# A change to a kernel

A Trainium2 kernel in Tile for eight cores. Each change is traced through the code before it is run; then its result is given, and at the end why.

## The inputs

From the reference program:

~~~python
kernel_name = 'mk_seq_postln_d1_jaxref_r8_3d1109'
~~~

The reference program's inputs, by name, type and shape, before any split over the cores:

~~~text
L0_attn_x: bfloat16 [4, 256, 256]
L0_attn_w_in: bfloat16 [1280, 256]
L0_attn_w_out: bfloat16 [256, 256]
L0_ffn_gate_w: bfloat16 [64, 256]
L0_ffn_experts_w1: bfloat16 [64, 176, 256]
L0_ffn_experts_w2: bfloat16 [64, 256, 176]
L0_ffn_shared_gate_up: bfloat16 [704, 256]
L0_ffn_shared_down: bfloat16 [256, 352]
~~~

## The kernel

This version passes the check below. Parts that the changes do not touch are left out, as marked.

~~~python
import numpy as np
import ml_dtypes
import concourse.bass as bass
from concourse import mybir
DT = mybir.dt
BF = DT.bfloat16
F32 = DT.float32
I32 = DT.int32
ALU = mybir.AluOpType
ACTF = mybir.ActivationFunctionType
ET = mybir.EngineType
GROUPS = [list(range(8))]
D = 256
T = 128
NE = 64
EI = 176
IA = 112
IB = 64
NJ = 11
NP = 4
CAP = 32
LIM = CAP
RMS_EPS = 1.1920928955078125e-07
LN_EPS = 1e-05
C_ID = 0
C_BLK = 384
C_TRI = 392
C_IOTA = 520
C_ONE = 1032
C_END = 1033
def input_shard_spec():
    return {"L0_attn_x": (("core_b", "hbm"), None, None)}
def _constants():
    bf = ml_dtypes.bfloat16
    identz = np.zeros((128, 384), np.float32)
    identz[:, 128:256] = np.eye(128)
    blk = np.kron(np.eye(8), np.full((16, 1), 1.0 / 16.0)).astype(np.float32)
    tri = np.triu(np.ones((128, 128), np.float32), 1) - 256.0 * np.eye(128, dtype=np.float32)
    slot = np.arange(CAP, dtype=np.float32)
    iota = np.repeat(np.where(slot < LIM, slot - 256.0, 256.0), 16)[None, :].repeat(128, 0)
    one = np.ones((128, 1), np.float32)
    return np.concatenate([identz, blk, tri, iota, one], axis=1).astype(bf)
def kernel(tc, ins, outs):
    nc = tc.nc
    V, S, G, PE, SP = nc.vector, nc.scalar, nc.gpsimd, nc.tensor, nc.sync
# ... lines 46 to 57 left out
    ) as wk, tc.psum_pool(name="ps", bufs=1) as ps, tc.manual_schedule():
        def st(shape, dtype, name):
            return sb.tile(shape, dtype, name=name)
        BUFS = {"t": 2, "p": 3, "m": 1, "f": 2}
        def pt(tag, name, dtype=F32):
            n = 1024 if dtype is BF else 512
            return ps.tile([128, n], dtype, name=name, tag=tag, bufs=BUFS[tag])
# ... lines 65 to 74 left out
        xg = st([128, 2, 8, 32], BF, "xg")
        ys = st([128, 8, 32], BF, "ys")
        yg = st([128, 8, 32], BF, "yg")
        ds0 = [st([128, 8, 2, CAP], BF, f"ds0{l}") for l in range(2)]
        dr0 = [st([128, 8, 2, CAP], BF, f"dr0{l}") for l in range(2)]
        ds_ = [None] + [st([128, 8, 2, 64], BF, f"ds{p}") for p in range(1, NP)]
        dr = [None] + [st([128, 8, 2, 2, CAP], BF, f"dr{p}") for p in range(1, NP)]
        es = [st([128, 2, 2, D], BF, f"es{p}") for p in range(NP)]
        er = [st([128, 2, 2, D], BF, f"er{p}") for p in range(NP)]
        fb = st([128, D], BF, "fb")
        fin = st([128, 8, D], BF, "fin")
        ident = cst[:, 128:256]
        ident_lo = cst[:, 128:384]
        ident_hi = cst[:, 0:256]
        blk = cst[:, C_BLK : C_BLK + 8]
        tri = cst[:, C_TRI : C_TRI + 128]
        iota = cst[:, C_IOTA : C_IOTA + 512].rearrange("p (s e) -> p s e", e=16)
        ones = cst[:, C_ONE : C_ONE + 1]
        two = st([128, 1], F32, "two")
        V.memset(two[:], 2.0)
        wz = st([128, 128], BF, "wz")
        V.memset(wz[:], 0.0)
        lneps = st([128, 1], F32, "lneps")
        V.memset(lneps[:], LN_EPS)
        junk = st([128, 1], F32, "junk")
        ind = st([128, 256], BF, "ind")
        extra = st([128, D], BF, "extra")
        G.memset(ind[:], 0.0)
        negm = st([128, 128], BF, "negm")
        G.memset(negm[:], -1.0 / D)
        G.memset(dnn[:, :, 352:384], 0.0)
        guT = st([128, 2, 736], BF, "guT")
        G.memset(guT[:, :, 704:736], 0.0)
        G.memset(ind[:].rearrange("p (c t) -> p c t", t=64)[:, :, 0:1], 1.0)
        pid_v = V.partition_id()
        half_v = pid_v // 4
        win_v = win_d.rearrange("(m c) d -> c m d", c=128)
        def load_win(eng, g):
            eng.dma_start(out=winn[:, 2 * g : 2 * g + 2], in_=win_v[:, 2 * g : 2 * g + 2])
        SP.dma_start(out=xn[:], in_=x_d[0].rearrange("(b t) d -> t b d", b=2))
        S.activation(out=junk[:], in_=two[:], func=ACTF.Sigmoid)
        S.dma_start(out=cst[:, 0:C_TRI], in_=consts[:, 0:C_TRI])
        load_win(SP, 0)
        load_win(S, 3)
        load_win(SP, 1)
        load_win(S, 2)
        load_win(SP, 4)
        S.dma_start(out=cst[:, C_TRI:], in_=consts[:, C_TRI:])
        SP.dma_start(out=gaten[:], in_=gate_d[:, :])
        SP.dma_start(out=woutn[:], in_=wout_d.rearrange("(m c) d -> c m d", c=128))
        SP.dma_start(out=gun[:], in_=gu_d.rearrange("(c p) d -> p c d", p=88))
        pid_s = SP.partition_id()
        SP.dma_start(
            out=w1n[:],
            in_=w1_d[bass.ds(pid_s * 8, 8)]
            .rearrange("e i h -> (e i) h")
            .rearrange("(j p) h -> p j h", p=128),
        )
        SP.dma_start(out=dnn[:, :, 0:352], in_=dn_d.rearrange("(m h) s -> h m s", m=2))
        shared = [xg[:], yg[:]] + [fin[32 * q : 32 * q + 32] for q in range(4)] + [t[:] for t in dr0 + dr[1:]] + [t[:] for t in er]
        with tc.collective(replica_groups=GROUPS, shared_outs=shared, sems=16) as cc:
            slot = [0]
            def send(dst, src, **pattern):
                k = slot[0]
                slot[0] += 1
                inc = cc.remote_dma_broadcast_einops(
                    dst, src, remote_sem=cc.sems[k], **pattern
                )
                cc.wait_inc(cc.sems[k], inc, acquire=[dst])
            def evac(eng, dst, src):
                if eng is S:
                    S.copy(out=dst, in_=src)
                else:
                    eng.tensor_copy(out=dst, in_=src)
            def transposes(t_, blocks, base=0):
                off = base
                for b in blocks:
                    r, c = b.shape
                    PE.transpose(t_[0:c, off : off + r], b, ident[0:r, 0:r])
                    off += r
            warm = pt("f", "warm")
            def keep_warm(n, reps=1, dst=None):
                for _ in range(reps):
                    PE.matmul(
                        (dst or warm)[:, 0 : 128 * n],
                        wz[:],
                        wz[:].unsqueeze(1).broadcast_to([128, n, 128]),
                        start=True,
                        stop=True,
                    )
# ... lines 165 to 169 left out
            def win_transpose(g, tag):
                tw = pt(tag, f"tw{g}", BF)
                transposes(
                    tw,
                    [
                        winn[:, 2 * g + mh, kk * 128 : (kk + 1) * 128]
                        for mh in range(2)
                        for kk in range(2)
                    ],
                )
                return tw
            def win_evac(g, tw):
                V.tensor_copy(
                    out=winT[:, g].rearrange("p k c -> p (k c)"),
                    in_=tw[:, bass.ds(half_v * 256, 256)],
                )
            def win_select(g):
                V.tensor_copy(
                    out=wsel[:, g],
                    in_=winn[:]
                    .rearrange("p m d -> p (m d)")[:, bass.ds(half_v * 256 + 512 * g, 256)],
                )
            def sel_transpose(g, tag):
                tw = pt(tag, f"tw{g}", BF)
                transposes(tw, [wsel[:, g, kk * 128 : (kk + 1) * 128] for kk in range(2)])
                return tw
            def sel_evac(eng, g, tw):
                evac(eng, winT[:, g].rearrange("p k c -> p (k c)"), tw[:, 0:256])
            def project(dst, g):
                for kk in range(2):
                    PE.matmul(dst, winT[:, g, kk, :], xT[:, kk, :], start=kk == 0, stop=kk == 1)
            psq = pt("p", "psq")[:, 0:256]
            psa = pt("p", "psa")[:, 0:256]
            pkv = pt("p", "pkv")
            psk, psv = pkv[:, 0:256], pkv[:, 256:512]
            tpx = pt("t", "tpx", BF)
            transposes(
                tpx, [xn[:, tb, kk * 128 : (kk + 1) * 128] for kk in range(2) for tb in range(2)]
            )
            V.tensor_copy(out=xT[:].rearrange("p k t -> p (k t)"), in_=tpx[:, 0:512])
            twq = win_transpose(0, "f")
            twa = win_transpose(3, "t")
            win_evac(0, twq)
            win_evac(3, twa)
            win_select(1)
            win_select(2)
            win_select(4)
            project(psq, 0)
            project(psa, 3)
            twk = sel_transpose(1, "f")
            twv = sel_transpose(2, "t")
            twg = sel_transpose(4, "m")
            G.tensor_copy(
                out=xs[:].rearrange("p k s j -> p k j s"),
                in_=xT[:].rearrange("p k (j s) -> p k j s", s=8),
            )
            sq = st([128, 256], BF, "sq")
            S.activation(out=sq[:], in_=psq, func=ACTF.Square)
            sg = st([128, 256], F32, "sg")
            S.activation(out=sg[:], in_=psa, func=ACTF.Sigmoid, bias=two[:])
            sel_evac(V, 1, twk)
            sel_evac(V, 2, twv)
            sel_evac(S, 4, twg)
            pms = pt("f", "pms")
            for tb in range(2):
                PE.matmul(
                    pms[:, tb * 8 : tb * 8 + 8],
                    sq[:, tb * 128 : (tb + 1) * 128],
                    blk,
                    start=True,
                    stop=True,
                )
            psg = pt("t", "psg")[:, 0:256]
            project(psk, 1)
            project(psv, 2)
            project(psg, 4)
            th = st([128, 256], F32, "th")
            S.activation(out=th[:], in_=psk, func=ACTF.Tanh)
            gt = st([128, 256], F32, "gt")
            S.activation(out=gt[:], in_=psg, func=ACTF.Sigmoid)
            nw = [st([128, 16], F32, f"nw{i}") for i in range(6)]
            msx, na, nb, y0, yb1, yb2 = (t[:] for t in nw)
            V.tensor_scalar(out=msx, in0=pms[:, 0:16], scalar1=RMS_EPS, scalar2=None, op0=ALU.add)
            def newton(y, ynew):
                G.tensor_tensor(out=nb, in0=y, in1=y, op=ALU.mult)
                G.tensor_tensor(out=nb, in0=nb, in1=msx, op=ALU.mult)
                G.tensor_scalar(
                    out=nb, in0=nb, scalar1=-0.5, scalar2=1.5, op0=ALU.mult, op1=ALU.add
                )
                G.tensor_tensor(out=ynew, in0=nb, in1=y, op=ALU.mult)
            ac = st([128, 256], F32, "ac")
            V.tensor_scalar(
                out=ac[:], in0=sg[:], scalar1=0.6, scalar2=0.9995, op0=ALU.max, op1=ALU.min
            )
            V.tensor_scalar(
                out=na.bitcast(I32),
                in0=msx.bitcast(I32),
                scalar1=1,
                scalar2=None,
                op0=ALU.logical_shift_right,
            )
            V.tensor_scalar(
                out=y0.bitcast(I32),
                in0=na.bitcast(I32),
                scalar1=-1.0,
                scalar2=float(0x5F3759DF),
                op0=ALU.mult,
                op1=ALU.add,
            )
            send(xg[:], xs[:], rearrange="R p k S j -> S p k R j")
            newton(y0, yb1)
            newton(yb1, yb2)
            pfx = st([128, 256], F32, "pfx")
            u6 = st([128, 256], F32, "u6")
            ug = st([128, 256], F32, "ug")
            mem = st([128, 256], F32, "mem")
            qa = st([128, 256], F32, "qa")
            qg = st([128, 256], F32, "qg")
            bn = st([128, 256], F32, "bn")
            y1 = st([128, 256], F32, "y1")
            rsb = st([128, 16, 16], BF, "rsb")
            V.tensor_tensor_scan(
                out=pfx[:], data0=ind[:], data1=ac[:], initial=0.0, op0=ALU.max, op1=ALU.mult
            )
            u6_i = V.scalar_tensor_tensor(
                out=u6[:], in0=th[:], scalar=1.0e6, in1=psv, op0=ALU.mult, op1=ALU.mult
            )
            V.tensor_mul(out=qa[:], in0=psq, in1=gt[:])
            V.scalar_tensor_tensor(
                out=ug[:], in0=pfx[:], scalar=1.0e-6, in1=u6[:], op0=ALU.min, op1=ALU.mult
            )
            V.scalar_tensor_tensor(
                out=bn[:], in0=gt[:], scalar=1.0, in1=psv, op0=ALU.subtract, op1=ALU.mult
            )
            V.tensor_tensor_scan(
                out=mem[:], data0=ac[:], data1=ug[:], initial=0.0, op0=ALU.mult, op1=ALU.add
            )
            def load_w2(q, after):
                d_ = SP.dma_start(
                    out=w2n[:, 4 * q : 4 * q + 4].rearrange("p e j i -> p e (j i)"),
                    in_=w2_d[bass.ds(pid_s * 8 + 4 * q, 4)].rearrange(
                        "e (p j) i -> p e (j i)", j=2
                    ),
                )
                tc.add_manual_dep(
                    d_.ins,
                    after.ins.name,
                    mybir.DependencyInfo(
                        mybir.DependencyClass.Sync, mybir.DependencyReason.DATA
                    ),
                    reason="bulk load queued after an exchange",
                )
            load_w2(0, u6_i)
            woutT = st([128, 2, D], BF, "woutT")
            gateT = st([128, 2, NE], BF, "gateT")
            dnT = st([128, 3, D], BF, "dnT")
            w1T = st([128, 2, NJ * 128], BF, "w1T")
            w2A = st([IA, 8, D], BF, "w2A")
            w2B = st([128, NP, D], BF, "w2B")
            def fill_wout(eng):
                t_ = pt("f", "fwo", BF)
                transposes(
                    t_, [woutn[:, m, kk * 128 : (kk + 1) * 128] for kk in range(2) for m in range(2)]
                )
                evac(eng, woutT[:].rearrange("p k d -> p (k d)"), t_[:, 0:512])
            def fill_gate(eng):
                t_ = pt("m", "fga", BF)
                transposes(t_, [gaten[:, kk * 128 : (kk + 1) * 128] for kk in range(2)])
                for kk in range(2):
                    evac(
                        eng,
                        gateT[:, kk].rearrange("q (p s l) -> q p s l", p=NP, s=8),
                        t_[:, kk * NE : (kk + 1) * NE].rearrange(
                            "q (s p l) -> q p s l", s=8, p=NP
                        ),
                    )
            def fill_gu(kk, eng, tag):
                t_ = pt(tag, "fgu", BF)
                transposes(t_, [gun[:, c, kk * 128 : (kk + 1) * 128] for c in range(8)])
                evac(eng, guT[:, kk, 0:704], t_[:, 0:704])
            def fill_dn_pe(tag):
                w2t["dn"] = t_ = pt(tag, "fdn", BF)
                transposes(
                    t_, [dnn[:, m, c * 128 : (c + 1) * 128] for c in range(3) for m in range(2)]
                )
            def fill_dn_evac(eng):
                evac(eng, dnT[:].rearrange("p c d -> p (c d)"), w2t["dn"][:, 0:768])
            def w1_blocks(n):
                return list(range(2 * n, min(NJ, 2 * n + 2)))
            def fill_w1_pe(n, tag):
                t_ = w2t["w1", n] = pt(tag, "fw1", BF)
                transposes(
                    t_,
                    [w1n[:, j, kk * 128 : (kk + 1) * 128] for kk in range(2) for j in w1_blocks(n)],
                )
            def fill_w1_evac(n, eng):
                w = len(w1_blocks(n)) * 128
                evac(
                    eng,
                    w1T[:, :, 256 * n : 256 * n + w],
                    w2t["w1", n][:, 0 : 2 * w].rearrange("p (k c) -> p k c", k=2),
                )
            def fill_w1(n, eng, tag):
                fill_w1_pe(n, tag)
                fill_w1_evac(n, eng)
            w2t = {}
            def fill_w2_pe(p, tag):
                t_ = w2t[p] = pt(tag, "fw2", BF)
                transposes(
                    t_, [w2n[:, 2 * p + l, j, 0:IA] for l in range(2) for j in range(2)]
                )
                for l in range(2):
                    for j in range(2):
                        PE.transpose(
                            t_[l * 64 : (l + 1) * 64, 512 + j * 128 : 640 + j * 128],
                            w2n[:, 2 * p + l, j, IA:EI],
                            ident,
                        )
            def fill_w2_evac(p, eng):
                evac(
                    eng,
                    w2A[:, 2 * p : 2 * p + 2].rearrange("i e d -> i (e d)"),
                    w2t[p][0:IA, 0:512],
                )
                evac(eng, w2B[:, p], w2t[p][:, 512:768])
            fill_wout(S)
            fill_gate(S)
            fill_gu(0, S, "t")
            pgm = pt("t", "pgm")
            for kk in range(2):
                PE.matmul(
                    pgm[:, 0:NE], negm[:], gateT[:, kk, :], start=kk == 0, stop=kk == 1
                )
            gm = st([128, NE], BF, "gm")
            S.copy(out=gm[:], in_=pgm[:, 0:NE])
            S.copy(out=rsb[:], in_=yb2.unsqueeze(2).broadcast_to([128, 16, 16]))
            fill_gu(1, S, "f")
            prs = pt("m", "prs")
            for tb in range(2):
                PE.matmul(
                    prs[:, tb * 128 : (tb + 1) * 128],
                    rsb[:, tb * 8 : tb * 8 + 8].rearrange("p h c -> p (h c)"),
                    ident,
                    start=True,
                    stop=True,
                )
            fill_w1(0, S, "t")
            fill_w1(1, S, "f")
            V.tensor_mul(out=qg[:], in0=prs[:, 0:256], in1=qa[:])
            V.tensor_mul(out=y1[:], in0=qg[:], in1=mem[:])
            last_y = V.tensor_sub(
                out=ys[:].rearrange("p s j -> p j s"),
                in0=y1[:].rearrange("p (j s) -> p j s", s=8),
                in1=bn[:].rearrange("p (j s) -> p j s", s=8),
            )
            send(yg[:], ys[:], rearrange="R p S j -> S p R j")
            load_w2(1, last_y)
            fill_w1(2, V, "t")
            fill_w1(3, V, "f")
            r1 = pt("p", "r1")
            r1t = pt("m", "r1t")
            for kk in range(2):
                PE.matmul(
                    r1[:, 0:D],
                    xg[:, kk, 0:4, :].rearrange("p b j -> p (b j)"),
                    ident_hi if kk else ident_lo,
                    start=kk == 0,
                    stop=False,
                )
            fill_w1(4, V, "t")
            fill_w1(5, V, "f")
            fill_w2_pe(0, "f")
            S.activation(out=junk[:], in_=two[:], func=ACTF.Sqrt)
            for hh in range(2):
                PE.matmul(
                    r1[:, 0:D],
                    yg[:, 4 * hh : 4 * hh + 4, :].rearrange("p b j -> p (b j)"),
                    woutT[:, hh, :],
                    start=False,
                    stop=hh == 1,
                )
            for dh in range(2):
                dst = r1t[:, dh * 128 : (dh + 1) * 128]
                PE.matmul(
                    dst,
                    ident,
                    xg[:, dh, 0:4, :].rearrange("p b j -> p (b j)"),
                    start=True,
                    stop=False,
                )
                for hh in range(2):
                    PE.matmul(
                        dst,
                        woutT[:, hh, dh * 128 : (dh + 1) * 128],
                        yg[:, 4 * hh : 4 * hh + 4, :].rearrange("p b j -> p (b j)"),
                        start=False,
                        stop=hh == 1,
                    )
            r1tb = st([128, 2, T], BF, "r1tb")
            S.copy(out=r1tb[:].rearrange("p k t -> p (k t)"), in_=r1t[:, 0:256])
            fill_dn_pe("t")
            def moments(src, tagname):
                stt = wk.tile([128, 6], F32, name="st" + tagname)
                V.bn_stats(out=stt[:], in_=src)
                mv = wk.tile([128, 2], F32, name="mv" + tagname)
                V.bn_aggr(out=mv[:], in_=stt[:])
                sd = wk.tile([128, 1], F32, name="sd" + tagname)
                S.activation(out=sd[:], in_=mv[:, 1:2], func=ACTF.Sqrt, bias=lneps[:])
                return mv, sd
            def inv_std(sd, tagname):
                rstd = wk.tile([128, 1], F32, name="rstd" + tagname)
                V.reciprocal(out=rstd[:], in_=sd[:])
                return rstd
            def normalize(dst, src, mv, rstd):
                V.tensor_scalar(
                    out=dst,
                    in0=src,
                    scalar1=mv[:, 0:1],
                    scalar2=rstd[:],
                    op0=ALU.subtract,
                    op1=ALU.mult,
                )
            mva, sda = moments(r1[:, 0:D], "a")
            fill_w2_evac(0, V)
            lg = pt("m", "lg")
            for kk in range(2):
                PE.matmul(
                    lg[:, 0:NE], r1tb[:, kk, :], gateT[:, kk, :], start=kk == 0, stop=False
                )
                PE.matmul(lg[:, 0:NE], r1tb[:, kk, :], gm[:], start=False, stop=kk == 1)
            fill_w2_pe(1, "f")
            top = st([128, 8], F32, "top")
            V.max(out=top[:], in_=lg[:, 0:NE])
            mask = st([128, NE], BF, "mask")
            V.tensor_scalar(
                out=mask[:], in0=lg[:, 0:NE], scalar1=top[:, 5:6], scalar2=None, op0=ALU.is_ge
            )
            rstda = inv_std(sda, "a")
            x1 = st([128, D], BF, "x1")
            normalize(x1[:], r1[:, 0:D], mva, rstda)
            fill_dn_evac(S)
            ppos = pt("t", "ppos")
            PE.matmul(ppos[:, 0:NE], tri, mask[:], start=True, stop=True)
            fill_w2_pe(2, "p")
            fill_w2_evac(1, S)
            fill_w2_evac(2, S)
            posm = st([128, NE], BF, "posm")
            V.tensor_copy(out=posm[:], in_=ppos[:, 0:NE])
            x1T = st([128, 2, T], BF, "x1T")
            def gate_up(dst, h):
                for c in range(3):
                    for kk in range(2):
                        PE.matmul(
                            dst[:, c * T : (c + 1) * T],
                            guT[:, kk, h * 352 + c * 128 : h * 352 + (c + 1) * 128],
                            x1T[:, kk, :],
                            start=kk == 0,
                            stop=kk == 1,
                        )
            oh = [st([128, CAP, 16], BF, f"oh{p}") for p in range(NP)]
            def onehot(p):
                V.tensor_tensor(
                    out=oh[p][:],
                    in0=posm[:, p * 16 : (p + 1) * 16].unsqueeze(1).broadcast_to([128, CAP, 16]),
                    in1=iota,
                    op=ALU.is_equal,
                )
            ovg = st([128, NE], BF, "ovg")
            G.tensor_scalar(
                out=ovg[:], in0=posm[:], scalar1=float(LIM - 256), scalar2=None, op0=ALU.is_ge
            )
            ovm = st([128, NE], BF, "ovm")
            G.tensor_tensor(out=ovm[:], in0=ovg[:], in1=mask[:], op=ALU.mult)
            ovi = st([1, 1], I32, "ovi")
            ovs = st([1, 1], F32, "ovs")
            def gather(p, kk, eng):
                pg = pt("p", f"pg{p}{kk}")
                PE.matmul(
                    pg[:],
                    x1[:, kk * 128 : (kk + 1) * 128],
                    oh[p][:].rearrange("t s e -> t e s"),
                    start=True,
                    stop=True,
                )
                evac(eng, ds_[p][:, :, kk, :], pg[:].rearrange("q (s c) -> q s c", s=8))
            def gather0(l, kk, eng):
                pg = pt("p", f"pg0{l}{kk}")
                PE.matmul(
                    pg[:, 0:256],
                    x1[:, kk * 128 : (kk + 1) * 128],
                    oh[0][:].rearrange("t s (r l) -> t l r s", l=2)[:, l],
                    start=True,
                    stop=True,
                )
                evac(
                    eng, ds0[l][:, :, kk, :], pg[:, 0:256].rearrange("q (r s) -> q r s", r=8)
                )
            def dispatch(p):
                send(
                    dr[p][:].rearrange("q r k l s -> q r (k l s)"),
                    ds_[p][:].rearrange("q s k c -> q s (k c)"),
                    rearrange="R q S c -> S q R c",
                )
            def dispatch_one(p, l):
                send(
                    dr0[l][:].rearrange("q r k s -> q r (k s)"),
                    ds0[l][:].rearrange("q s k c -> q s (k c)"),
                    rearrange="R q S c -> S q R c",
                )
            def count_overflow():
                pov = pt("f", "pov")
                PE.matmul(pov[0:1, 0:NE], ones, ovm[:], start=True, stop=True)
                V.tensor_reduce(out=ovs[:], in_=pov[0:1, 0:NE], axis=mybir.AxisListType.X, op=ALU.add)
                V.tensor_copy(out=ovi[:], in_=ovs[:])
            def overflow_experts():
                cov = st([128, NE], F32, "cov")
                V.tensor_mul(
                    out=cov[:].rearrange("t (s p l) -> t p s l", s=8, p=NP),
                    in0=ovm[:].rearrange("t (p s l) -> t p s l", s=8, p=NP),
                    in1=cmb[:].rearrange("t (p s l) -> t p s l", s=8, p=NP),
                )
                acc = st([128, D], F32, "acc")
                V.memset(acc[:], 0.0)
                with tc.For_i(0, NE, 1) as e:
                    fa = st([IA, D], BF, "fa")
                    fb_ = st([IB, D], BF, "fb_")
                    fw = st([128, 2, EI], BF, "fw")
                    w1e = w1_d[bass.ds(e, 1)].rearrange("e i h -> (e i) h")
                    SP.dma_start(out=fa[:], in_=w1e[0:IA])
                    SP.dma_start(out=fb_[:], in_=w1e[IA:EI])
                    SP.dma_start(
                        out=fw[:],
                        in_=w2_d[bass.ds(e, 1)].rearrange("e (q j) i -> q (e j) i", j=2),
# ... lines 603 to 647 left out
            ohc = [st([128, CAP, 16], BF, f"ohc{p}") for p in range(NP)]
            def weigh(p, eng):
                eng.tensor_tensor(
                    out=ohc[p][:],
                    in0=cmb[:, p * 16 : (p + 1) * 16].unsqueeze(1).broadcast_to([128, CAP, 16]),
                    in1=oh[p][:],
                    op=ALU.mult,
                )
            def scatter_matrix(p):
                to = pt("f", "to", BF)
                ohv = ohc[p][:].rearrange("t (h a) (s l) -> t l h (a s)", h=2, l=2)
                transposes(to, [ohv[:, l, h] for l in range(2) for h in range(2)])
                evac(V, ohT[p][:].rearrange("q l h t -> q (l h t)"), to[:, 0:512])
            hA, hB = {}, {}
            def slots(p, kk, l):
                v = dr[p][:, :, kk, l, :] if p else dr0[l][:, :, kk, :]
                return v.rearrange("q r s -> q s r")
            def layer1(p):
                pa = pt("t", "pa")
                pbk = bank_b[:, (p % 2) * 256 : (p % 2) * 256 + 256]
                for l in range(2):
                    c0 = (2 * p + l) * EI
                    for kk in range(2):
                        PE.matmul(
                            pbk[l * 64 : (l + 1) * 64, :],
                            w1T[:, kk, c0 + IA : c0 + EI],
                            slots(p, kk, l),
                            start=kk == 0,
                            stop=kk == 1,
                        )
                for l in range(2):
                    c0 = (2 * p + l) * EI
                    for kk in range(2):
                        PE.matmul(
                            pa[0:IA, l * 256 : (l + 1) * 256],
                            w1T[:, kk, c0 : c0 + IA],
                            slots(p, kk, l),
                            start=kk == 0,
                            stop=kk == 1,
                        )
                hB[p] = wk.tile([128, CAP, 8], BF, name="hB")
                S.activation(
                    out=hB[p][:].rearrange("i s r -> i (s r)"),
                    in_=pbk,
                    func=ACTF.Silu,
                )
                hA[p] = wk.tile([IA, 2, CAP, 8], BF, name="hA")
                S.activation(
                    out=hA[p][:].rearrange("i l s r -> i (l s r)"),
                    in_=pa[0:IA, :],
                    func=ACTF.Silu,
                )
            def mmA(py, p, l, h, first, stop):
                PE.matmul(
                    py[:, h * 256 : (h + 1) * 256],
                    hA[p][:, l, h * 16 : (h + 1) * 16, :].rearrange("i s r -> i (s r)"),
                    w2A[:, 2 * p + l, :],
                    start=first,
                    stop=stop,
                )
            def mmB(py, p, l, h, first, stop):
                rows = slice(l * 64, (l + 1) * 64)
                PE.matmul(
                    py[:, h * 256 : (h + 1) * 256],
                    hB[p][rows, h * 16 : (h + 1) * 16, :].rearrange("i s r -> i (s r)"),
                    w2B[rows, p, :],
                    start=first,
                    stop=stop,
                )
            def send_back(p, ls):
                send(
                    er[p][:, ls].rearrange("q l h d -> q (l h d)"),
                    es[p][:, ls].rearrange("q l h d -> q (l h d)"),
                    rearrange="R (a S) f -> S (a R) f",
                )
            def layer2(p):
                py = [pt("p", f"py{l}") for l in range(2)]
                for mm, h, first in ((mmA, 0, True), (mmA, 1, False), (mmB, 0, False), (mmB, 1, False)):
                    for l in range(2):
                        mm(py[l], p, l, h, first, mm is mmB and h == 1)
                for l in range(2):
                    evac(S if l else V, es[p][:, l].rearrange("q h d -> q (h d)"), py[l][:])
                send_back(p, slice(0, 2))
            def layer2_last(p):
                py = [[pt("t" if l and h else "p", f"pz{l}{h}") for l in range(2)] for h in range(2)]
                for mm, h, first in ((mmA, 0, True), (mmA, 1, True), (mmB, 0, False), (mmB, 1, False)):
                    for l in range(2):
                        mm(py[h][l], p, l, h, first, not first)
                    if not first:
                        for l in range(2):
                            evac(
                                V if l else S,
                                es[p][:, h, l],
                                py[h][l][:, h * 256 : (h + 1) * 256],
                            )
                        send_back(p, slice(h, h + 1))
            def combine(p, last=False):
                for h in range(2):
                    for l in range(2):
                        PE.matmul(
                            pf[:, 0:D],
                            ohT[p][:, l, h, :],
                            er[p][:, h, l, :] if p == NP - 1 else er[p][:, l, h, :],
                            start=False,
                            stop=last and l == 1 and h == 1,
                        )
            tx1 = pt("t", "tx1", BF)
            transposes(tx1, [x1[:, kk * 128 : (kk + 1) * 128] for kk in range(2)])
            onehot(0)
            V.tensor_copy(out=x1T[:].rearrange("p k t -> p (k t)"), in_=tx1[:, 0:256])
            onehot(1)
            gather0(0, 0, S)
            gather0(0, 1, V)
            dispatch_one(0, 0)
            gather0(1, 0, S)
            psG = pt("f", "psG")
            gate_up(psG, 0)
            gather0(1, 1, V)
            dispatch_one(0, 1)
            hr = st([128, 1], F32, "hr")
            V.tensor_scalar(out=hr[:], in0=rstda[:], scalar1=0.5, scalar2=None, op0=ALU.mult)
            gather(1, 0, S)
            tin = st([128, NE], F32, "tin")
            V.tensor_scalar(
                out=tin[:],
                in0=lg[:, 0:NE],
                scalar1=top[:, 0:1],
                scalar2=hr[:],
                op0=ALU.subtract,
                op1=ALU.mult,
            )
            onehot(2)
            gather(1, 1, S)
            dispatch(1)
            psU = pt("f", "psU")
            gate_up(psU, 1)
            onehot(3)
            S.activation(out=junk[:], in_=two[:], func=ACTF.Silu)
            fill_w2_pe(3, "p")
            gather(2, 0, V)
            gather(2, 1, V)
            dispatch(2)
            fill_w2_evac(3, V)
            bank_b = pt("m", "bank_b")
            layer1(0)
            tl = st([128, NE], F32, "tl")
            S.activation(out=tl[:], in_=tin[:], func=ACTF.Tanh)
            sgs = st([128, 384], BF, "sgs")
            S.activation(out=sgs[:], in_=psG[:, 0:384], func=ACTF.Silu)
            den = st([128, NE], F32, "den")
            G.tensor_scalar(
                out=den[:], in0=tl[:], scalar1=-1.0, scalar2=1.0, op0=ALU.mult, op1=ALU.add
            )
            gather(3, 0, S)
# ... lines 802 to 806 left out
            )
            rden = st([128, NE], F32, "rden")
            V.reciprocal(out=rden[:], in_=den[:])
            ex = st([128, NE], F32, "ex")
            V.scalar_tensor_tensor(
                out=ex[:], in0=tl[:], scalar=1.0, in1=rden[:], op0=ALU.add, op1=ALU.mult
            )
            cw = st([128, NE], F32, "cw")
            csum = st([128, 1], F32, "csum")
            V.scalar_tensor_tensor(
                out=cw[:],
                in0=mask[:],
                scalar=1.0,
                in1=ex[:],
                op0=ALU.mult,
                op1=ALU.mult,
                accum_out=csum[:],
            )
            rsum = st([128, 1], F32, "rsum")
            V.reciprocal(out=rsum[:], in_=csum[:])
            cmb = st([128, NE], BF, "cmb")
            V.tensor_scalar(out=cmb[:], in0=cw[:], scalar1=rsum[:], scalar2=None, op0=ALU.mult)
            weigh(0, V)
            weigh(1, G)
            weigh(2, G)
            layer1(1)
            layer2(0)
            count_overflow()
            weigh(3, G)
            layer1(2)
            scatter_matrix(0)
            layer2(1)
            layer1(3)
            scatter_matrix(1)
            layer2(2)
            scatter_matrix(2)
            pf = pt("f", "pf")
            PE.matmul(
                pf[:, 0:D],
                ident,
                x1[:].rearrange("t (q j) -> t j q", j=2),
                start=True,
                stop=False,
            )
            for c in range(3):
                PE.matmul(
                    pf[:, 0:D],
                    hsh[:, c, :],
                    dnT[:, c, :].rearrange("s (q j) -> s j q", j=2),
                    start=False,
                    stop=False,
                )
            combine(0)
            layer2_last(3)
            scatter_matrix(3)
            S.activation(out=junk[:], in_=two[:], func=ACTF.Sqrt)
            combine(1)
            n_over = nc.values_load(ovi[0:1, 0:1], min_val=0, max_val=6 * T)
            with tc.If(n_over > 0):
                overflow_experts()
            combine(2)
            combine(3, last=True)
            mvf, sdf = moments(pf[:, 0:D], "f")
            normalize(
                fb[:].rearrange("t (q j) -> t j q", j=2),
                pf[:, 0:D].rearrange("t (j q) -> t j q", j=2),
                mvf,
                inv_std(sdf, "f"),
            )
            outv = out_d.rearrange("g t d -> (g t) d").rearrange("(t r) d -> t r d", r=8)
            for q in range(4):
                rows = slice(32 * q, 32 * q + 32)
                send(fin[rows], fb[rows, :], repeat="R p d -> S p R d")
            for q in range(4):
                rows = slice(32 * q, 32 * q + 32)
                (S if q % 2 else SP).dma_start(out=outv[rows], in_=fin[rows])
~~~

## The check

Each version is built for the chip and then run in the instruction-level simulator with its race detector on. The run must end, and the outputs must be finite and agree with the reference within bounds. A version can fail by a data race, a semaphore race, a deadlock, NaN or inf, wrong values, a read of memory that it has not written, or a refusal by the build. The simulator fills memory that was never written with NaN and refuses most reads of bytes that still belong to an earlier tile. Tile gives a tile its slot at its first write; tiles of one tag take their slots in the order in which the code first writes them, while other ready work may be reordered; a deadlock over slots is found when the kernel is built.

## Change 1, to the kernel above

~~~diff
--- before.py
+++ after.py
@@ -131,7 +131,7 @@
             .rearrange("(j p) h -> p j h", p=128),
         )
         SP.dma_start(out=dnn[:, :, 0:352], in_=dn_d.rearrange("(m h) s -> h m s", m=2))
-        shared = [xg[:], yg[:]] + [fin[32 * q : 32 * q + 32] for q in range(4)] + [t[:] for t in dr0 + dr[1:]] + [t[:] for t in er]
+        shared = [xg[:], yg[:]] + [fin[a:b] for a, b in ((0, 16), (16, 48), (48, 88), (88, 128))] + [t[:] for t in dr0 + dr[1:]] + [t[:] for t in er]
         with tc.collective(replica_groups=GROUPS, shared_outs=shared, sems=16) as cc:
             slot = [0]
             def send(dst, src, **pattern):
@@ -199,9 +199,9 @@
                 for kk in range(2):
                     PE.matmul(dst, winT[:, g, kk, :], xT[:, kk, :], start=kk == 0, stop=kk == 1)
             psq = pt("p", "psq")[:, 0:256]
-            psa = pt("p", "psa")[:, 0:256]
-            pkv = pt("p", "pkv")
-            psk, psv = pkv[:, 0:256], pkv[:, 256:512]
+            pak = pt("p", "pak")
+            psa, psk = pak[:, 0:256], pak[:, 256:512]
+            psv = pt("p", "psv")[:, 0:256]
             tpx = pt("t", "tpx", BF)
             transposes(
                 tpx, [xn[:, tb, kk * 128 : (kk + 1) * 128] for kk in range(2) for tb in range(2)]
@@ -216,29 +216,31 @@
             win_select(4)
             project(psq, 0)
             project(psa, 3)
+            sq = st([128, 256], BF, "sq")
+            S.activation(out=sq[:], in_=psq, func=ACTF.Square)
+            sg = st([128, 256], F32, "sg")
+            S.activation(out=sg[:], in_=psa, func=ACTF.Sigmoid, bias=two[:])
             twk = sel_transpose(1, "f")
+            pms = pt("f", "pms")
+            for tb in range(2):
+                PE.matmul(
+                    pms[:, tb * 8 : tb * 8 + 8],
+                    sq[:, tb * 128 : (tb + 1) * 128],
+                    blk,
+                    start=True,
+                    stop=True,
+                )
             twv = sel_transpose(2, "t")
             twg = sel_transpose(4, "m")
             G.tensor_copy(
                 out=xs[:].rearrange("p k s j -> p k j s"),
                 in_=xT[:].rearrange("p k (j s) -> p k j s", s=8),
             )
-            sq = st([128, 256], BF, "sq")
-            S.activation(out=sq[:], in_=psq, func=ACTF.Square)
-            sg = st([128, 256], F32, "sg")
-            S.activation(out=sg[:], in_=psa, func=ACTF.Sigmoid, bias=two[:])
+            msx = st([128, 16], F32, "msx")[:]
             sel_evac(V, 1, twk)
-            sel_evac(V, 2, twv)
+            V.tensor_scalar(out=msx, in0=pms[:, 0:16], scalar1=RMS_EPS, scalar2=None, op0=ALU.add)
+            sel_evac(S, 2, twv)
             sel_evac(S, 4, twg)
-            pms = pt("f", "pms")
-            for tb in range(2):
-                PE.matmul(
-                    pms[:, tb * 8 : tb * 8 + 8],
-                    sq[:, tb * 128 : (tb + 1) * 128],
-                    blk,
-                    start=True,
-                    stop=True,
-                )
             psg = pt("t", "psg")[:, 0:256]
             project(psk, 1)
             project(psv, 2)
@@ -247,9 +249,7 @@
             S.activation(out=th[:], in_=psk, func=ACTF.Tanh)
             gt = st([128, 256], F32, "gt")
             S.activation(out=gt[:], in_=psg, func=ACTF.Sigmoid)
-            nw = [st([128, 16], F32, f"nw{i}") for i in range(6)]
-            msx, na, nb, y0, yb1, yb2 = (t[:] for t in nw)
-            V.tensor_scalar(out=msx, in0=pms[:, 0:16], scalar1=RMS_EPS, scalar2=None, op0=ALU.add)
+            na, nb, y0, yb1, yb2 = (st([128, 16], F32, f"nw{i}")[:] for i in range(5))
             def newton(y, ynew):
                 G.tensor_tensor(out=nb, in0=y, in1=y, op=ALU.mult)
                 G.tensor_tensor(out=nb, in0=nb, in1=msx, op=ALU.mult)
@@ -257,16 +257,16 @@
                     out=nb, in0=nb, scalar1=-0.5, scalar2=1.5, op0=ALU.mult, op1=ALU.add
                 )
                 G.tensor_tensor(out=ynew, in0=nb, in1=y, op=ALU.mult)
-            ac = st([128, 256], F32, "ac")
-            V.tensor_scalar(
-                out=ac[:], in0=sg[:], scalar1=0.6, scalar2=0.9995, op0=ALU.max, op1=ALU.min
-            )
             V.tensor_scalar(
                 out=na.bitcast(I32),
                 in0=msx.bitcast(I32),
                 scalar1=1,
                 scalar2=None,
                 op0=ALU.logical_shift_right,
+            )
+            ac = st([128, 256], F32, "ac")
+            V.tensor_scalar(
+                out=ac[:], in0=sg[:], scalar1=0.6, scalar2=0.9995, op0=ALU.max, op1=ALU.min
             )
             V.tensor_scalar(
                 out=y0.bitcast(I32),
@@ -304,6 +304,7 @@
             V.tensor_tensor_scan(
                 out=mem[:], data0=ac[:], data1=ug[:], initial=0.0, op0=ALU.mult, op1=ALU.add
             )
+            V.tensor_mul(out=qg[:], in0=qa[:], in1=mem[:])
             def load_w2(q, after):
                 d_ = SP.dma_start(
                     out=w2n[:, 4 * q : 4 * q + 4].rearrange("p e j i -> p e (j i)"),
@@ -414,9 +415,8 @@
                     stop=True,
                 )
             fill_w1(0, S, "t")
-            fill_w1(1, S, "f")
-            V.tensor_mul(out=qg[:], in0=prs[:, 0:256], in1=qa[:])
-            V.tensor_mul(out=y1[:], in0=qg[:], in1=mem[:])
+            fill_w1_pe(1, "f")
+            V.tensor_mul(out=y1[:], in0=prs[:, 0:256], in1=qg[:])
             last_y = V.tensor_sub(
                 out=ys[:].rearrange("p s j -> p j s"),
                 in0=y1[:].rearrange("p (j s) -> p j s", s=8),
@@ -424,6 +424,7 @@
             )
             send(yg[:], ys[:], rearrange="R p S j -> S p R j")
             load_w2(1, last_y)
+            fill_w1_evac(1, V)
             fill_w1(2, V, "t")
             fill_w1(3, V, "f")
             r1 = pt("p", "r1")
@@ -436,9 +437,6 @@
                     start=kk == 0,
                     stop=False,
                 )
-            fill_w1(4, V, "t")
-            fill_w1(5, V, "f")
-            fill_w2_pe(0, "f")
             S.activation(out=junk[:], in_=two[:], func=ACTF.Sqrt)
             for hh in range(2):
                 PE.matmul(
@@ -467,7 +465,7 @@
                     )
             r1tb = st([128, 2, T], BF, "r1tb")
             S.copy(out=r1tb[:].rearrange("p k t -> p (k t)"), in_=r1t[:, 0:256])
-            fill_dn_pe("t")
+            fill_w2_pe(0, "p")
             def moments(src, tagname):
                 stt = wk.tile([128, 6], F32, name="st" + tagname)
                 V.bn_stats(out=stt[:], in_=src)
@@ -497,21 +495,27 @@
                     lg[:, 0:NE], r1tb[:, kk, :], gateT[:, kk, :], start=kk == 0, stop=False
                 )
                 PE.matmul(lg[:, 0:NE], r1tb[:, kk, :], gm[:], start=False, stop=kk == 1)
+            fill_w1_pe(4, "t")
+            fill_dn_pe("t")
+            fill_w1_pe(5, "f")
             fill_w2_pe(1, "f")
             top = st([128, 8], F32, "top")
             V.max(out=top[:], in_=lg[:, 0:NE])
+            rstda = inv_std(sda, "a")
             mask = st([128, NE], BF, "mask")
             V.tensor_scalar(
                 out=mask[:], in0=lg[:, 0:NE], scalar1=top[:, 5:6], scalar2=None, op0=ALU.is_ge
             )
-            rstda = inv_std(sda, "a")
             x1 = st([128, D], BF, "x1")
             normalize(x1[:], r1[:, 0:D], mva, rstda)
+            fill_w1_evac(4, S)
             fill_dn_evac(S)
+            fill_w2_evac(1, S)
+            fill_w1_evac(5, S)
             ppos = pt("t", "ppos")
             PE.matmul(ppos[:, 0:NE], tri, mask[:], start=True, stop=True)
+            PE.matmul(ppos[0:1, NE : 2 * NE], ones, mask[:], start=True, stop=True)
             fill_w2_pe(2, "p")
-            fill_w2_evac(1, S)
             fill_w2_evac(2, S)
             posm = st([128, NE], BF, "posm")
             V.tensor_copy(out=posm[:], in_=ppos[:, 0:NE])
@@ -527,21 +531,14 @@
                             stop=kk == 1,
                         )
             oh = [st([128, CAP, 16], BF, f"oh{p}") for p in range(NP)]
-            def onehot(p):
-                V.tensor_tensor(
+            def onehot(p, eng=V):
+                eng.tensor_tensor(
                     out=oh[p][:],
                     in0=posm[:, p * 16 : (p + 1) * 16].unsqueeze(1).broadcast_to([128, CAP, 16]),
                     in1=iota,
                     op=ALU.is_equal,
                 )
-            ovg = st([128, NE], BF, "ovg")
-            G.tensor_scalar(
-                out=ovg[:], in0=posm[:], scalar1=float(LIM - 256), scalar2=None, op0=ALU.is_ge
-            )
-            ovm = st([128, NE], BF, "ovm")
-            G.tensor_tensor(out=ovm[:], in0=ovg[:], in1=mask[:], op=ALU.mult)
             ovi = st([1, 1], I32, "ovi")
-            ovs = st([1, 1], F32, "ovs")
             def gather(p, kk, eng):
                 pg = pt("p", f"pg{p}{kk}")
                 PE.matmul(
@@ -576,12 +573,13 @@
                     ds0[l][:].rearrange("q s k c -> q s (k c)"),
                     rearrange="R q S c -> S q R c",
                 )
-            def count_overflow():
-                pov = pt("f", "pov")
-                PE.matmul(pov[0:1, 0:NE], ones, ovm[:], start=True, stop=True)
-                V.tensor_reduce(out=ovs[:], in_=pov[0:1, 0:NE], axis=mybir.AxisListType.X, op=ALU.add)
-                V.tensor_copy(out=ovi[:], in_=ovs[:])
             def overflow_experts():
+                ovg = st([128, NE], BF, "ovg")
+                V.tensor_scalar(
+                    out=ovg[:], in0=posm[:], scalar1=float(LIM - 256), scalar2=None, op0=ALU.is_ge
+                )
+                ovm = st([128, NE], BF, "ovm")
+                V.tensor_tensor(out=ovm[:], in0=ovg[:], in1=mask[:], op=ALU.mult)
                 cov = st([128, NE], F32, "cov")
                 V.tensor_mul(
                     out=cov[:].rearrange("t (s p l) -> t p s l", s=8, p=NP),
@@ -756,6 +754,7 @@
             onehot(0)
             V.tensor_copy(out=x1T[:].rearrange("p k t -> p (k t)"), in_=tx1[:, 0:256])
             onehot(1)
+            onehot(3, G)
             gather0(0, 0, S)
             gather0(0, 1, V)
             dispatch_one(0, 0)
@@ -764,6 +763,9 @@
             gate_up(psG, 0)
             gather0(1, 1, V)
             dispatch_one(0, 1)
+            V.tensor_reduce(
+                out=ovi[:], in_=ppos[0:1, NE : 2 * NE], axis=mybir.AxisListType.X, op=ALU.max
+            )
             hr = st([128, 1], F32, "hr")
             V.tensor_scalar(out=hr[:], in0=rstda[:], scalar1=0.5, scalar2=None, op0=ALU.mult)
             gather(1, 0, S)
@@ -781,7 +783,6 @@
             dispatch(1)
             psU = pt("f", "psU")
             gate_up(psU, 1)
-            onehot(3)
             S.activation(out=junk[:], in_=two[:], func=ACTF.Silu)
             fill_w2_pe(3, "p")
             gather(2, 0, V)
@@ -831,7 +832,6 @@
             weigh(2, G)
             layer1(1)
             layer2(0)
-            count_overflow()
             weigh(3, G)
             layer1(2)
             scatter_matrix(0)
@@ -861,8 +861,8 @@
             scatter_matrix(3)
             S.activation(out=junk[:], in_=two[:], func=ACTF.Sqrt)
             combine(1)
-            n_over = nc.values_load(ovi[0:1, 0:1], min_val=0, max_val=6 * T)
-            with tc.If(n_over > 0):
+            most = nc.values_load(ovi[0:1, 0:1], min_val=0, max_val=T)
+            with tc.If(most > LIM):
                 overflow_experts()
             combine(2)
             combine(3, last=True)
@@ -874,9 +874,8 @@
                 inv_std(sdf, "f"),
             )
             outv = out_d.rearrange("g t d -> (g t) d").rearrange("(t r) d -> t r d", r=8)
-            for q in range(4):
-                rows = slice(32 * q, 32 * q + 32)
-                send(fin[rows], fb[rows, :], repeat="R p d -> S p R d")
-            for q in range(4):
-                rows = slice(32 * q, 32 * q + 32)
-                (S if q % 2 else SP).dma_start(out=outv[rows], in_=fin[rows])
+            rows = [slice(a, b) for a, b in ((0, 16), (16, 48), (48, 88), (88, 128))]
+            for r in rows:
+                send(fin[r], fb[r, :], repeat="R p d -> S p R d")
+            for q, r in enumerate(rows):
+                (S if q % 2 else SP).dma_start(out=outv[r], in_=fin[r])
~~~

### Trace

1. Hunks in order.
- `shared` and the final loop: `fin` is cut 0:16, 16:48, 48:88, 88:128 instead of four 32s.
- `psa` and `psk` share one "p" tile `pak`; `psv` gets its own.
- `sq`, `sg`, `pms`, `msx` are issued earlier; `sel_evac(2)` goes to S.
- Five `nw` tiles plus a tile `msx`; `na` moves ahead of `ac`.
- `qg = qa*mem` moves up to right after the scan for `mem`; `y1 = prs*qg`.
- `fill_w1` 1, 4, 5, `fill_dn_pe`, `fill_w2_pe(0)` move; some tags and engines change.
- `ppos[0:1, 64:128]` receives expert counts; `ovi` is their max, and the branch tests `> LIM`.
- `ovg`, `ovm` move inside the branch, on V.
- `onehot(3)` runs on G.

2. Final slices. Lengths are 16, 32, 40, 40, total 128, with no gap or overlap. `shared` and `rows` hold the same tuples, so each `dst` matches a registered region. The output DMAs use the same `r` as the sends and follow all four sends, each with `acquire=[dst]`. Starts 16, 48 and 88 would matter for a compute engine; here only DMAs touch the slices, and `fb` is written whole by `normalize`. Could a 40-row transfer miscount? The Trainium skill's DMA page has 40 partitions using ten engines rather than sixteen. The wait does not assume a count: `inc` is what `remote_dma_broadcast_einops` returns. How that helper treats 40 rows is not printed; a small doubt stays.

3. Semaphores. Sends: xg, yg, two dr0, three dr, three er, two er[3], four fin: 2+2+3+3+2+4 = 16. `sems=16` holds, and each `k` is used once.

4. `pak`. `project(psa, 3)` opens and closes a group in columns 0:256; later `project(psk, 1)` starts in 256:512 of the same bank. Does the second start destroy psa? The Trainium skill's PSUM page says a first matmul clears written-bits over the bank, not data, and the psa group has already stopped. S reads psa into `sg` before psk in code order, and Tile orders accesses of two engines to one bank. `th` reads psk later on S. No group is open twice.

5. Tags "f" and "t" early. "f": warm, twq, twk, pms, fwo. twk takes warm's slot, pms takes twq's after `win_evac(0)`. PE stands at pms until S has made `sq` from psq, which PE projected earlier; S has nothing before `sq` that waits for later PE work. "t": tpx, twa, twv, psg; psg needs twa, evacuated by `win_evac(3)`. `winT[:,2]` now comes from S, before `th`, and `project(psv, 2)` waits for it. No cycle. Lines 165 to 169 are left out; they precede these definitions and are unchanged.

6. Names. `msx` is written by V from `pms` before `na` reads it; `na` before `y0`; the generator yields five views for five names. `qg` is allocated with `qa` and written after `qa` and `mem` exist. The new `y1` has one PSUM operand, `prs`, and one SBUF operand. The product is only reassociated in fp32, so the difference is rounding.

7. Fills. `w2t` is bound before the first `fill_w1_pe` call.
- "t": fgu0, pgm, fw1_0, fw1_2, fw1_4, fdn, ppos, tx1. fw1_4 takes fw1_0's slot (S evacuated it), fdn takes fw1_2's (V), ppos takes fw1_4's after S evacuates, tx1 takes fdn's.
- "f": fgu1, fw1_1, fw1_3, fw1_5, fw2_1, psG. fw1_5 needs `fill_w1_evac(1, V)`, which follows `last_y`; `last_y` needs prs, issued on PE earlier. psG needs fw2_1, evacuated by S.
- "p": psq, pak, psv, r1, fw2_0, fw2_2, pg00. r1 follows `th`; fw2_0 follows `qa`; fw2_2 follows `bn`; the next follows `fill_w2_evac(0, V)`.
- "m": prs, r1t, lg: `y1` frees prs, `r1tb` frees r1t.

Could S and PE lock around ppos? S's four evacuations need fw1_4, fdn, fw2_1 and fw1_5, all issued on PE before ppos. S's earlier work, `r1tb` and `sda`, depends on r1 and r1t only. It drains.

8. Coverage of w1T: n = 0..5 are all evacuated, n=5 with one block of 128 columns, before `layer1(0)`. `w2A` and `w2B` for p = 0..3 each still have one PE fill and one evacuation. Experts 2 and 3 for `fill_w2_pe(1)` come from `load_w2(0)`.

9. Counts. `ones` is [128,1], `mask` [128,64], so the output [1,64] fits `ppos[0:1, 64:128]`. Its start clears bits in quadrant 0 while the tri group is already closed, leaving columns 0:64 intact for `posm`. `tensor_reduce` on V reads fp32 PSUM and writes int32 SBUF. Can the build object to int32 output? The operation is max, not an accumulation, and the values are at most 128, so conversion is exact. ppos stays live until this reduce; the next tile on its slot is `pa` in `layer1(0)`, after it, and nothing ahead of the reduce on V needs `pa`.

10. Meaning of the test. The old sum was positive when a selected token had position at least 32; positions run 0 to count-1, so this equals some count above 32. `most > LIM` is the same condition, and `max_val=T=128` bounds it. Inside the branch `ovg` and `ovm` are written on V from `posm` and `mask` before `cov` reads `ovm`. Part of overflow_experts is left out (lines 603 to 647). The removed `ovs` has no printed reader.

11. `onehot(3, G)` has both inputs and output in SBUF, none in PSUM, which GpSimd requires. `posm` is written earlier by V; `oh[3]` is first read by `gather(3, ...)` and `weigh(3, G)`, later. Tile supplies the cross-engine waits.

12. Weighing. No place traced ends in a fault. The riskiest new access is psk starting in psa's bank, closed by the finished psa group and Tile's ordering of `sg` before it. Residual doubts are the 40-row broadcast and the int32 reduce. The forecast is that the version passes.

Verdict before the run: it passes the check (chance of passing: 82 in 100).

### Result

The version was refused by the build.

~~~text
AssertionError: tensor_tensor on nc.gpsimd: is_equal with in0 dt.bfloat16, in1 dt.bfloat16 and out dt.bfloat16 has no Pool-engine datapath: with a floating-point out the Pool engine runs only pow, or add, subtract and mult on floating-point inputs (neuron-cc: NCC_IBIR766 "the Pool engine only supports pow/add/subtract/mult for float TensorTensor", or NCC_IXCG966 / NCC_IXCG083 when in0 is a 32- or 64-bit integer); use nc.vector.tensor_tensor
~~~

## Trying a fix

The message refuses a `tensor_tensor` on `nc.gpsimd` with `is_equal`, both inputs and output bfloat16: for a floating-point output the Pool engine has only pow, add, subtract and mult. The added call `onehot(3, G)` sets it off: it passes `G` into `eng.tensor_tensor(... op=ALU.is_equal)`, whose operands `posm`, `iota` and `oh[3]` are all BF. Step 11 checked only memory spaces and order. The comparison needs an engine that has it, before `gather(3, 0, S)` reads `oh[3]`. The other `onehot` calls default to V. `weigh` and `newton` on G use mult, and the moved `ovm` product is on V, so no other printed call has the slip. Running it on V after `gate_up(psU, 1)` keeps the gathers for passes 0 and 1 ahead of it; V at the new place would put it before `gather0(0, 1, V)`.

~~~diff
--- before.py
+++ after.py
@@ -755,5 +755,4 @@
             V.tensor_copy(out=x1T[:].rearrange("p k t -> p (k t)"), in_=tx1[:, 0:256])
             onehot(1)
-            onehot(3, G)
             gather0(0, 0, S)
             gather0(0, 1, V)
@@ -784,4 +783,5 @@
             psU = pt("f", "psU")
             gate_up(psU, 1)
+            onehot(3)
             S.activation(out=junk[:], in_=two[:], func=ACTF.Silu)
             fill_w2_pe(3, "p")
~~~

The one refused comparison moves to the Vector engine, where the same helper already builds `oh[0]` to `oh[2]`, and its place is the one it had in the passing kernel. It needs only `posm` and `iota`, adds no tile or semaphore, and precedes both readers of `oh[3]`. The remaining risk is a second fault that the refusal hid: the int32 output of the max reduce, or the 40-row broadcasts. Neither shows a clear fault in the printed code. Chance of passing: 82 in 100.

The patched version passed the check.

The run confirms that the patch cures the fault for the check: the comparison leaves Pool, and the int32 output of the reduce and the 40-row broadcasts passed too. It was not run on a chip. Given up is the change's use of G for `onehot(3)` and its earlier place, with any overlap that allowed. The `eng=V` parameter stays, now unused, so the same slip remains open there. The return to the old place was not tested alone.

## Why change 1 failed

With a floating-point output, a Pool `tensor_tensor` may run only pow, or add, subtract and mult on floating-point inputs; the rule comes from the message of the build. Before the change, `onehot` wrote `V.tensor_tensor` outright, so no call could send its comparison to Pool. The new `eng` parameter took that protection away.

On a chip. The build refuses this version, so no program exists and nothing reaches a chip.

The trace in hindsight. Step 11 went wrong. It closed `onehot(3, G)` with "both inputs and output in SBUF, none in PSUM, which GpSimd requires": memory and order were checked, the ALU operation and dtypes were not. The printed code gave a hint: the passing kernel's printed two-tensor operations on G are all `ALU.mult`, and its one printed comparison on G, `ovg`, is a `tensor_scalar`, while every `onehot` compared on V. A two-tensor comparison on G was a form without precedent there.

Step 12 was wrong about the version as a whole: it found no fault and forecast a pass. The three risks that it named, the shared bank, the 40-row broadcast and the int32 `tensor_reduce`, are all still in the patched version, which passed.

To carry over. When a change moves a `tensor_tensor` from `nc.vector` to `nc.gpsimd`, check its operation together with the dtypes as well as the operands' memory: with a floating-point output Pool takes only pow, or add, subtract and mult on floating-point inputs, so an `is_equal` of two tensors with such an output belongs on the Vector engine.
